# A change to a kernel

A Trainium2 kernel in raw Bass. Each change is traced through the code before it is run; then its result is given, and at the end why.

## The inputs

From the reference program:

~~~python
kernel_name = 'mk_adj_ffn_d2_adj_r2_7f5fae'
~~~

The reference program's inputs, by name, type and shape:

~~~text
x: float32 [4096, 128]
adj: float32 [4096, 4096]
L0_gnn_W: float32 [128, 128]
L0_gnn_B: float32 [128]
L0_ffn_W_ih: float32 [512, 128]
L0_ffn_W_hh: float32 [512, 128]
L0_ffn_b_ih: float32 [512]
L0_ffn_b_hh: float32 [512]
L0_ffn_W_lin: float32 [2, 128]
L0_ffn_b_lin: float32 [2]
L0_ffn_fw_att: float32 [1, 128]
L0_ffn_bw_att: float32 [1, 128]
L1_gnn_neigh_W: float32 [128, 128]
L1_gnn_lin_W: float32 [128, 256]
L1_ffn_ln1_w: float32 [128]
L1_ffn_ln2_w: float32 [128]
L1_ffn_wq: float32 [128, 128]
L1_ffn_wk: float32 [64, 128]
L1_ffn_wv: float32 [64, 128]
L1_ffn_wo: float32 [128, 128]
L1_ffn_router_w: float32 [8, 128]
L1_ffn_w1: float32 [8, 341, 128]
L1_ffn_w2: float32 [8, 128, 341]
L1_ffn_w3: float32 [8, 341, 128]
~~~

## The kernel

This version passes the check below. Parts that the changes do not touch are left out, as marked.

~~~python
import concourse.bass as bass
from concourse import mybir
from contextlib import ExitStack
import numpy as np
F32 = mybir.dt.float32
BF16 = mybir.dt.bfloat16
F16 = mybir.dt.float16
I32 = mybir.dt.int32
ACT = mybir.ActivationFunctionType
ALU = mybir.AluOpType
AX = mybir.AxisListType
RMAX = bass.bass_isa.ReduceOp.max
P = 128
N = 4096
NT = N // P
G = 512
NG = N // G
TPG = G // P
NHEAD, NKV, HD = 4, 2, 32
# ... lines 20 to 27 left out
    def __init__(self, eng, sem, start=0):
        self.eng, self.sem, self.start, self.n = eng, sem, start, 0
# ... lines 30 to 37 left out
class Phase:
    used = []
    def __init__(self, nc, name):
        self.nc, self.name, self.stack = nc, name, ExitStack()
# ... lines 42 to 46 left out
    def sb(self, name, shape, dt=F32):
        return self.stack.enter_context(self.nc.sbuf_tensor(f"{self.name}_{name}", shape, dt))
    def ps(self, name, shape, dt=F32):
        return self.stack.enter_context(self.nc.psum_tensor(f"{self.name}_{name}", shape, dt))
    def sem(self, name):
        s = self.nc.alloc_semaphore(f"{self.name}_{name}")
        Phase.used.append(s)
        return s
# ... lines 55 to 88 left out
def normalise(nc, name, T, src, dst, dst_t, rms_weight=None, eps=1e-5, tiles=NT):
    with Phase(nc, name) as ph:
# ... lines 91 to 101 left out
        def _(dve):
# ... lines 103 to 109 left out
            if rms_weight is None:
                nc.vector.tensor_scalar(var[:, :], mv[:, :, 1], eps, None, ALU.add).then_inc(var_ready, 1)
            else:
                s.done(nc.vector.tensor_tensor(tmp[:, :], mv[:, :, 0], mv[:, :, 0], ALU.mult))
                nc.vector.scalar_tensor_tensor(out=var[:, :], in0=mv[:, :, 1], scalar=eps, in1=tmp[:, :],
                                               op0=ALU.add, op1=ALU.add).then_inc(var_ready, 1)
# ... lines 116 to 122 left out
            for t in range(tiles):
                if rms_weight is None:
                    nc.vector.tensor_scalar(dst[:, t, :], src[:, t, :], mv[:, t, 0:1], inv[:, t:t + 1],
                                            ALU.subtract, ALU.mult).then_inc(rows_ready, 1)
# ... lines 127 to 140 left out
        def _(act):
            act.wait_ge(var_ready, 1)
            nc.scalar.activation(root[:, :], var[:, :], ACT.Sqrt).then_inc(root_ready, 1)
            for g in range(tiles // TPG if dst_t is not None else 0):
                act.wait_ge(transposed, g + 1)
                nc.scalar.copy(dst_t[:, g * G:(g + 1) * G], tp[g % 2][:, :]).then_inc(copied, 1)
def load(nc, name, *pairs):
    with Phase(nc, f"load_{name}") as ph:
# ... lines 149 to 151 left out
        def _(sp):
            for dst, src in pairs:
                sp.dma_start(dst, src).then_inc(loaded, 16)
            sp.wait_ge(loaded, 16 * len(pairs))
# ... lines 156 to 181 left out
LEAD = 4
def lead(eng, *sems):
    for s in sems:
        eng.sem_inc(s, LEAD)
def neighbour_product(nc, T):
    SB = 4
    NP = NT // SB
    NR = 4
    with Phase(nc, "gnn") as ph:
        ring = ph.sb("ring", [P, NR, TPG, SB, P])
        pair = ph.sb("pair", [P, TPG, 2, P])
# ... lines 193 to 203 left out
        units = [(g, p) for g in range(NG) for p in range(NP)]
# ... lines 205 to 239 left out
        def _(act):
            for g in range(NG):
                act.wait_ge(multiplied, (g + 1) * NP)
                nc.scalar.copy(T.agg_t[:, g * G:(g + 1) * G], acc[g % 2][:, :]).then_inc(copied, 1)
# ... lines 244 to 255 left out
        def _(dve):
# ... lines 257 to 281 left out
            for u, (g, p) in enumerate(units):
                prepare(u)
                dve.wait_ge(loaded[u % NR], 16 * (u // NR + 1))
                if p == 0:
                    if g >= 2:
                        dve.wait_ge(counted, g - 1)
                    nc.vector.tensor_tensor(dsum[g % 2][:, :, :, :], ring[:, u % NR, :, 0:2, :],
                                            ring[:, u % NR, :, 2:4, :], ALU.add).then_inc(ring_added, 1)
                else:
# ... lines 291 to 294 left out
                    nc.vector.tensor_tensor(pair[:, :, :, :], ring[:, u % NR, :, 0:2, :],
                                            ring[:, u % NR, :, 2:4, :], ALU.add).then_inc(ring_added, 1)
                    dve.wait_ge(ring_added, u + 1)
                    nc.vector.tensor_tensor(dsum[g % 2][:, :, :, :], dsum[g % 2][:, :, :, :], pair[:, :, :, :],
                                            ALU.add).then_inc(summed, 1)
            dve.wait_ge(counted, NG)
# ... lines 301 to 312 left out
def lstm(nc, T):
# ... lines 314 to 319 left out
    with Phase(nc, "lstm") as ph:
# ... lines 321 to 338 left out
        scale = ph.sb("scale", [P, 2])
# ... lines 340 to 345 left out
        high_ready, low_ready, full_ready = ph.sem("high_ready"), ph.sem("low_ready"), ph.sem("full_ready")
# ... lines 347 to 382 left out
        def _(pe):
# ... lines 384 to 389 left out
            def step(n):
                t, i = divmod(n, P)
                def part(w, g, k):
# ... lines 393 to 395 left out
                pe.wait_ge(high_ready, n + 1)
# ... lines 397 to 403 left out
                part(0, 2, LOW).then_inc(gates_ready, 1)
                part(1, 3, HIGH)
                part(0, 3, LOW).then_inc(gate_o_ready, 1)
# ... lines 407 to 437 left out
        def _(act):
# ... lines 439 to 442 left out
            def step(n):
                t, i = divmod(n, P)
                act.wait_ge(gates_ready, n + 1)
                nc.scalar.activation(tanhs_of_gates, gates[t % 2][:, i, :], ACT.Tanh,
                                     scale=unscale).then_inc(tanhs_ready, 1)
# ... lines 448 to 450 left out
                nc.scalar.activation(tanh_o[:, :], gate_o[t % 2][:, i:i + 1], ACT.Tanh,
                                     scale=unscale).then_inc(tanh_o_ready, 1)
                nc.scalar.activation(tanh_o_beside, gate_o[t % 2][:, i:i + 1], ACT.Tanh,
                                     scale=unscale).then_inc(tanh_o_beside_ready, 1)
                act.wait_ge(c_ready, n + 1)
                nc.scalar.activation(tanh_c, sums[:, 2:3], ACT.Tanh, scale=0.5).then_inc(tanh_c_ready, 1)
# ... lines 457 to 464 left out
            def beside(v):
# ... lines 466 to 478 left out
                if q is not None and r in (7, 12):
# ... lines 480 to 482 left out
                    nc.scalar.activation(sens[:, q % 2, c], sens[:, q % 2, c], ACT.Exp, scale=-2.0).then_inc(sens_ready, 1)
                t = tile_at(v, 12, 0)
                if t is not None:
                    act.wait_ge(transposed, t + 1)
                    nc.scalar.copy(T.xn_t[:, t * P:(t + 1) * P], gate_o[t % 2][:, :]).then_inc(xt_ready, 1)
# ... lines 488 to 494 left out
        def _(dve):
# ... lines 496 to 498 left out
            for g, src in enumerate(GATES):
                cols = slice(src * P, (src + 1) * P)
# ... lines 501 to 511 left out
            nc.vector.tensor_scalar(scale[:, 1:2], scale[:, 0:1], 2.0 ** -13, None, ALU.mult).then_inc(scale_ready, 1)
# ... lines 513 to 523 left out
            nc.vector.memset(h_parts[:, NH - 1, HIGH:HIGH + 1], 0.0).then_inc(high_ready, 1)
            nc.vector.memset(h_parts[:, NH - 1, LOW:LOW + 1], 0.0).then_inc(low_ready, 1)
            dve.wait_ge(minus_one_ready, 1)
            def step(n):
# ... lines 528 to 538 left out
                nc.vector.scalar_tensor_tensor(out=h_parts[:, n % NH, HIGH:HIGH + 1], in0=tanh_o[:, :], scalar=1.0,
                                               in1=tanh_c, op0=ALU.add, op1=ALU.mult).then_inc(high_ready, 1)
                dve.wait_ge(guard_ready, n + 1)
                nc.vector.scalar_tensor_tensor(out=kept, in0=sums_again[:, 2:3].broadcast_to([P, 2]), scalar=0.5,
                                               in1=guard[:, :].broadcast_to([P, 2]), op0=ALU.mult,
                                               op1=ALU.add).then_inc(c_kept, 1)
                dve.wait_ge(high_ready, n + 2)
                dve.wait_ge(tanh_o_beside_ready, n + 1)
                nc.vector.tensor_tensor_scan(out=h_parts[:, n % NH, 2:4], data0=both_tanh[:, :], data1=h_parts[:, n % NH, 0:2],
                                             initial=1.0, op0=ALU.mult, op1=ALU.subtract).then_inc(low_ready, 1)
                dve.wait_ge(c_kept, n + 2)
                nc.vector.reciprocal(tanhs[:, 5:6], tanhs[:, 1:2]).then_inc(inverse_ready, 1)
                nc.vector.scalar_tensor_tensor(out=T.hid_t[:, n:n + 1], in0=tanh_o[:, :], scalar=1.0,
                                               in1=tanh_c, op0=ALU.add, op1=ALU.mult).then_inc(full_ready, 1)
            def beside(v):
# ... lines 554 to 572 left out
                if t is not None:
                    dve.wait_ge(multiplied, (t + 1) * NT)
                    nc.vector.tensor_tensor(T.x[:, t, :], T.x[:, t, :], acc[t % 2][:, :], ALU.add).then_inc(x_added, 1)
# ... lines 576 to 586 left out
                if t is not None:
# ... lines 588 to 590 left out
                    nc.vector.tensor_scalar(var[:, :], mv[:, 1:2], 1e-5, None, ALU.add).then_inc(var_ready, 1)
# ... lines 592 to 597 left out
                if t is not None:
                    dve.wait_ge(shifted_ready, t + 1)
                    nc.vector.tensor_scalar(inv[0][:, :].bitcast(I32), shifted[:, :], -1.0, FIRST_GUESS, ALU.mult,
                                            ALU.add).then_inc(guess_ready, 1)
# ... lines 602 to 630 left out
def add_sequence_sums(nc, T):
    with Phase(nc, "sums") as ph:
# ... lines 633 to 637 left out
        w = ph.sb("w", [P, N])
        inc = ph.sb("inc", [P, N])
        zero = ph.sb("zero", [P, G])
        cols = ph.sb("cols", [P, 6])
# ... lines 642 to 653 left out
        def _(pe):
            pe.wait_ge(ready, 1)
            for g in range(NG):
# ... lines 657 to 662 left out
            for g in range(NG):
# ... lines 664 to 671 left out
        def _(act):
            act.wait_ge(ready, 1)
            for g in range(NG):
# ... lines 675 to 680 left out
        def _(dve):
# ... lines 682 to 686 left out
            s.mark(nc.vector.tensor_scalar(cols[:, 0:2], att[:, :], 0.5, None, ALU.mult))
            s.sync()
            s.mark(nc.vector.tensor_tensor(cols[:, 2:3], cols[:, 0:1], cols[:, 1:2], ALU.subtract))
            nc.vector.tensor_scalar(cols[:, 3:4], cols[:, 0:1], -1.0, None, ALU.mult).then_inc(ready, 1)
            for g in range(NG):
                c = slice(g * G, (g + 1) * G)
                dve.wait_ge(one_ready, g + 1)
                s.done(nc.vector.scalar_tensor_tensor(out=cls[:, :], in0=logit[g % 2][:, 0, :], scalar=blin[:, 0:1],
                                                      in1=one[g % 2][:, :], op0=ALU.add, op1=ALU.is_lt))
# ... lines 696 to 698 left out
                s.done(nc.vector.tensor_tensor_scan(out=inc[:, c], data0=w[:, c], data1=zero[:, :],
                                                    initial=start, op0=ALU.add, op1=ALU.add))
            s.done(nc.vector.tensor_tensor(cols[:, 4:5], inc[:, N - 1:N], cols[:, 1:2], ALU.mult))
            def add_back(g):
                dve.wait_ge(transposed, g + 1)
                o = T.x[:, TPG * g:TPG * (g + 1), :]
                nc.vector.tensor_tensor(o, o, back[g % 2][:, :, :], ALU.add).then_inc(added, 1)
            for g in range(NG):
                c = slice(g * G, (g + 1) * G)
                s.done(nc.vector.scalar_tensor_tensor(out=T.hid_t[:, c], in0=inc[:, c], scalar=cols[:, 2:3],
                                                      in1=T.hid_t[:, c], op0=ALU.mult, op1=ALU.add))
                s.done(nc.vector.scalar_tensor_tensor(out=T.hid_t[:, c], in0=w[:, c], scalar=cols[:, 3:4],
                                                      in1=T.hid_t[:, c], op0=ALU.mult, op1=ALU.add))
                nc.vector.tensor_scalar(T.hid_t[:, c], T.hid_t[:, c], cols[:, 4:5], None,
                                        ALU.add).then_inc(update_ready, 1)
                if g >= 1:
                    add_back(g - 1)
            add_back(NG - 1)
def combine_neighbours(nc, T):
    with Phase(nc, "combine") as ph:
# ... lines 719 to 727 left out
        def _(pe):
            pe.wait_ge(loaded, 16)
            for g in range(NG):
                if g >= 2:
                    pe.wait_ge(added, g - 1)
                for k in range(TPG):
                    c = slice((TPG * g + k) * P, (TPG * g + k + 1) * P)
# ... lines 735 to 738 left out
        def _(dve):
            for g in range(NG):
                dve.wait_ge(multiplied, g + 1)
                for k in range(TPG):
                    t = TPG * g + k
                    last = nc.vector.scalar_tensor_tensor(out=T.x[:, t, :], in0=nb[g % 2][:, k, :],
                                                          scalar=T.deg[:, t:t + 1], in1=T.x[:, t, :],
                                                          op0=ALU.mult, op1=ALU.add)
                last.then_inc(scaled, 1)
                dve.wait_ge(scaled, g + 1)
                o = T.x[:, TPG * g:TPG * (g + 1), :]
                nc.vector.tensor_tensor(o, o, own[g % 2][:, :, :], ALU.add).then_inc(added, 1)
def split_heads(nc, T):
    NQK = NHEAD + NKV
    NB = 4
    with Phase(nc, "heads") as ph:
        wv = ph.sb("wv", [P, NKV * HD])
        cos = [ph.sb(f"cos{i}", [P, G]) for i in range(2)]
# ... lines 757 to 768 stand in the diff
        def stack(n):
            h = units[n][1]
            return T.q_parts[h] if h < NHEAD else T.k_parts[h - NHEAD]
# ... lines 772 to 777 stand in the diff
        def _(sp):
            sp.dma_start(wv[:, :], T.D["wv"]).then_inc(loaded, 16)
            for g in range(NG):
                if g >= 2:
                    sp.wait_ge(turned_by, NQK * (g - 1))
                for quad in range(4):
                    rows = slice(quad * HD, (quad + 1) * HD)
                    sp.dma_start(cos[g % 2][rows, :], T.D["cos"][:, g * G:(g + 1) * G]).then_inc(tables[g % 2], 16)
                    sp.dma_start(sin[g % 2][rows, :], T.D["sin"][:, g * G:(g + 1) * G]).then_inc(tables[g % 2], 16)
        @block.tensor
        def _(pe):
            pe.wait_ge(loaded, 16)
            for n, (g, h) in enumerate(units):
                if n >= 2:
                    pe.wait_ge(turned_by, n - 1)
                x = T.xn_t[:, g * G:(g + 1) * G]
                nc.tensor.matmul(plain[n % 2][:, :], T.wqk[:, h, 0, :], x, start=True, stop=True)
                nc.tensor.matmul(turned[n % 2][:, :], T.wqk[:, h, 1, :], x, start=True, stop=True).then_inc(projected, 1)
                if h == NQK - 1:
                    if g >= 2:
                        pe.wait_ge(v_stored, g - 1)
                    for k in range(TPG):
                        t = TPG * g + k
                        last = nc.tensor.matmul(vp[g % 2][:, k, :], T.xn_t[:, t * P:(t + 1) * P], wv[:, :],
                                                start=True, stop=True)
                    last.then_inc(v_ready, 1)
        @block.vector
        def _(dve):
            for kv in range(NKV):
                nc.vector.memset(T.k_parts[kv][3 * HD:3 * HD + 2, :], MAX_UNIT)
# ... lines 808 to 815 stand in the diff
                    dve.wait_ge(tables[g % 2], (g // 2 + 1) * 8 * 16)
                dve.wait_ge(projected, n + 1)
                if n >= 2:
# ... lines 819 to 854 stand in the diff
        flat_ready, placed, split = ph.sem("flat_ready"), ph.sem("placed"), ph.sem("split")
        block = ph.block()
        def pairs(g):
# ... lines 858 to 863 stand in the diff
        def _(pe):
            lead(pe, scored)
            def flatten(g):
                pe.wait_ge(halves_ready, TPG * (g + 1))
                if g >= 1:
                    pe.wait_ge(placed, g)
                for h in range(NHEAD):
                    for k in range(TPG):
                        last = nc.tensor.transpose(flat[:, h, k * P:(k + 1) * P], halves[g % 2][:, k, h, :],
                                                   T.ident16[:, :])
                last.then_inc(flat_ready, 1)
            for g in range(NG):
                with pe.Fori(0, 2) as two:
                    for half in range(2):
                        for h in range(NHEAD):
                            for c in range(pairs(g)):
                                u = (half * NHEAD + h) * pairs(g) + c
                                at = before(g) + two * (2 * NHEAD * pairs(g)) + u
                                q = (g * TPG + two * 2 + half) * P
                                pe.wait_ge(reduced, LEAD + at - (u + unread(g, u) if u < 3 else 2))
# ... lines 884 to 892 stand in the diff
                                                                .rearrange("p a s -> p (a s)"),
                                                                start=False, stop=True)
                                last.then_inc(scored, 1)
                if g >= 1:
                    flatten(g - 1)
            flatten(NG - 1)
        @block.vector
        def _(dve):
            lead(dve, reduced)
            for g in range(NG):
                with dve.Fori(0, 2) as two:
                    for half in range(2):
                        for h in range(NHEAD):
                            for c in range(pairs(g)):
# ... lines 907 to 912 stand in the diff
                                                     AX.X).then_inc(reduced, 1)
                        done = before(g) + (two * 2 + half + 1) * (NHEAD * pairs(g))
                        tile = two * 2 + half
                        dve.wait_ge(reduced, LEAD + done)
                        nc.vector.tensor_reduce(neg[:, half, :], part[:, half, :, 0:pairs(g)], AX.X, ALU.max,
                                                negate=True).then_inc(neg_ready, 1)
                        dve.wait_ge(neg_ready, g * TPG + tile + 1)
                        if g >= 2:
                            dve.wait_ge(flat_ready, g - 1)
                        nc.vector.tensor_scalar(halves[g % 2][:, bass.ds(tile, 1), :, 0].rearrange("p a h -> p (a h)"),
                                                neg[:, half, :], 1 / MAX_UNIT, None, ALU.mult).then_inc(high_ready, 1)
                        dve.wait_ge(high_ready, g * TPG + tile + 1)
                        nc.vector.scalar_tensor_tensor(
                            out=halves[g % 2][:, bass.ds(tile, 1), :, 1].rearrange("p a h -> p (a h)"),
                            in0=neg[:, half, :], scalar=1 / MAX_UNIT,
                            in1=halves[g % 2][:, bass.ds(tile, 1), :, 0].rearrange("p a h -> p (a h)"),
                            op0=ALU.mult, op1=ALU.subtract).then_inc(halves_ready, 1)
        @block.gpsimd
        def _(pool):
            def part(i):
                return T.v_parts[:, :, :, i * HD:(i + 1) * HD]
            s = Steps(pool, split)
            s.done(nc.gpsimd.tensor_copy(part(0), T.v[:, :, :, :]))
            s.done(nc.gpsimd.tensor_tensor(T.v[:, :, :, :], T.v[:, :, :, :], part(0), ALU.subtract))
            s.done(nc.gpsimd.tensor_copy(part(1), T.v[:, :, :, :]))
# ... lines 938 to 948 stand in the diff
        sc = [ph.ps(f"sc{i}", [P, 2, G]) for i in range(2)]
        heads = [ph.ps(f"heads{h}", [VW, G]) for h in range(NHEAD)]
        exp32 = [T.xn_t[:, i * 2 * G:(i + 1) * 2 * G].rearrange("p (k q) -> p k q", k=2) for i in range(4)]
        high = [ph.sb(f"high{i}", [P, 2, G], F16) for i in range(2)]
        low = [ph.sb(f"low{i}", [P, 2, G], F16) for i in range(2)]
        ot = ph.sb("ot", [VW, NHEAD, G])
        wo = ph.sb("wo", [VW, NHEAD, P + 1])
        inv = ph.sb("inv", [P, 2, NHEAD])
        shift = ph.sb("shift", [P, 1])
        loaded, wo_zeroed, wo_one = ph.sem("loaded"), ph.sem("wo_zeroed"), ph.sem("wo_one")
        scored, exps_ready, multiplied = ph.sem("scored"), ph.sem("exps_ready"), ph.sem("multiplied")
        high_ready, low_ready, shift_ready = ph.sem("high_ready"), ph.sem("low_ready"), ph.sem("shift_ready")
        heads_out, projected = ph.sem("heads_out"), ph.sem("projected")
        inv_ready, head_added, added = ph.sem("inv_ready"), ph.sem("head_added"), ph.sem("added")
        block = ph.block()
        UP = 2 * NHEAD
        def before(g):
            return sum(UP * (k + 1) for k in range(g))
        def queries(u, diag):
            return slice(2 * P if diag and u >= NHEAD else 0, G)
        @block.sync
        def _(sp):
            sp.wait_ge(wo_zeroed, 1)
            for part in range(3):
                sp.dma_start(wo[part * HD:(part + 1) * HD, :, 0:P],
                             T.D["wo"].rearrange("(h d) o -> d h o", d=HD)).then_inc(loaded, 16)
        @block.tensor
        def _(pe):
            lead(pe, multiplied, scored)
            pe.wait_ge(loaded, 3 * 16)
            pe.wait_ge(wo_one, 1)
            def score(g, at, u, tile, diag):
                pr, h = divmod(u, NHEAD)
                c = queries(u, diag)
                pe.wait_ge(exps_ready, LEAD + at - 1)
                for k in range(2):
                    o = sc[u % 2][:, k, c]
                    st = (tile + 2 * pr + k) * P
                    keys = bass.ds(st, P)
                    qs = slice(g * G + c.start, (g + 1) * G)
                    last = nc.tensor.matmul(o, T.k_parts[h // 2][0:3 * HD + 2, keys], T.q_parts[h][0:3 * HD + 2, qs],
# ... lines 990 to 993 left out
                last.then_inc(scored, 1)
            def multiply(g, at, u, tile, diag, first=False):
                pr, h = divmod(u, NHEAD)
                c = queries(u, diag)
                pe.wait_ge(low_ready, LEAD + at + 1)
                for k in range(2):
                    values = T.v_parts[:, bass.ds(tile + 2 * pr + k, 1), h // 2, :].rearrange("p a m -> p (a m)")
                    for part in (high, low):
                        last = nc.tensor.matmul(heads[h][:, c], values, part[u % 2][:, k, c],
                                                start=(first and pr == 0 and k == 0 and part is high),
                                                stop=True, skip_group_check=True)
                last.then_inc(multiplied, 1)
            def project(g, k):
                for h in range(NHEAD):
                    o = sc[k % 2][:, h // 2, (h % 2) * (P + 1):(h % 2 + 1) * (P + 1)]
                    last = nc.tensor.matmul(o, ot[:, h, k * P:(k + 1) * P], wo[:, h, :], start=True, stop=True)
                last.then_inc(projected, 1)
            def two_pairs(g, it, diag=False, first=False):
                at0 = before(g) + it * UP
                for u in range(UP):
                    if first and g >= 1 and u in (2, 4):
                        pe.wait_ge(heads_out, 2 * g)
                        for k in (u - 2, u - 1):
                            pe.wait_ge(exps_ready, LEAD + at0 + k + 1)
# ... lines 1018 to 1026 left out
            for g in range(NG):
                if g >= 1:
                    two_pairs(g, 0, first=True)
                if g >= 2:
                    with pe.Fori(1, g) as it:
                        two_pairs(g, it)
                two_pairs(g, g, diag=True, first=(g == 0))
                for v in range(UP - SKEW, UP):
                    multiply(g, before(g) + g * UP + v, v, g * TPG, True)
            pe.wait_ge(heads_out, 2 * NG)
            for k in range(TPG):
                if k >= 2:
                    pe.wait_ge(added, TPG * (NG - 1) + k - 1)
                project(NG - 1, k)
        @block.scalar
        def _(act):
            lead(act, exps_ready)
# ... lines 1044 to 1046 left out
            def exps(at0, diag):
                for u in range(UP):
                    at = at0 + u
                    c = queries(u, diag)
                    act.wait_ge(scored, LEAD + at + 1)
                    act.wait_ge(low_ready, LEAD + at - 3)
                    exp = nc.scalar.activation(exp32[u % 4][:, :, c], sc[u % 2][:, :, c], ACT.Exp,
                                               bias=shift[:, :], scale=unscale)
                    if u % 2:
                        act.wait_ge(multiplied, LEAD + at - 1)
                        exp = nc.scalar.activation(high[u % 2][:, :, c], sc[u % 2][:, :, c], ACT.Exp,
                                                   bias=shift[:, :], scale=unscale)
                    exp.then_inc(exps_ready, 1)
            for g in range(NG):
                if g >= 1:
                    with act.Fori(0, g) as it:
                        exps(before(g) + it * UP, False)
                exps(before(g) + g * UP, True)
                act.wait_ge(multiplied, LEAD + before(g + 1))
                if g >= 1:
                    act.wait_ge(projected, TPG * g)
                for h in range(2):
                    last = nc.scalar.copy(ot[:, h, :], heads[h][:, :])
# ... lines 1070 to 1077 left out
        def _(dve):
            lead(dve, high_ready, low_ready)
            def add_tile(g, k):
# ... lines 1081 to 1088 left out
                for h in range(NHEAD):
# ... lines 1090 to 1092 left out
                    if h < NHEAD - 1:
                        ins.then_inc(head_added, 1)
                        dve.wait_ge(head_added, (NHEAD - 1) * t + h + 1)
                ins.then_inc(added, 1)
            def split(at0, highs, diag, projection=None):
                for u in range(UP):
# ... lines 1099 to 1101 left out
                    at = at0 + u
                    c = queries(u, diag)
                    dve.wait_ge(exps_ready, LEAD + at + 1)
                    dve.wait_ge(multiplied, LEAD + at - 1)
                    if u % 2 == 0:
                        nc.vector.tensor_copy(high[0][:, :, c], exp32[u % 4][:, :, c]).then_inc(high_ready, 1)
                        dve.wait_ge(high_ready, LEAD + highs + u // 2 + 1)
                    nc.vector.tensor_tensor(low[u % 2][:, :, c], exp32[u % 4][:, :, c], high[u % 2][:, :, c],
                                            ALU.subtract).then_inc(low_ready, 1)
            for g in range(NG):
# ... lines 1112 to 1117 left out
                dve.wait_ge(multiplied, LEAD + before(g + 1))
# ... lines 1119 to 1125 left out
def route(nc, T):
    with Phase(nc, "route") as ph:
# ... lines 1128 to 1170 left out
        def _(act):
            act.wait_ge(less_max_ready, 1)
            nc.scalar.activation(e[:, :, :], logits[:, :, :], ACT.Exp).then_inc(exps_ready, 1)
            for g in range(NG):
                act.wait_ge(transposed, g + 1)
                act.wait_ge(route_zeroed, 1)
                nc.scalar.copy(T.route_t[0:2 * NE, g * G:(g + 1) * G], back[g % 2][:, :]).then_inc(copied, 1)
        @block.vector
        def _(dve):
# ... lines 1180 to 1193 left out
            nc.vector.tensor_tensor(logits[:, :, :], logits[:, :, :], wide(neg[:, :]), ALU.add).then_inc(less_max_ready, 1)
# ... lines 1195 to 1222 left out
            nc.vector.scalar_tensor_tensor(out=parts[:, :, 1, :], in0=hot[:, 0, :, :], scalar=ROUTE_SCALE,
                                           in1=high16[:, :, :], op0=ALU.mult, op1=ALU.subtract).then_inc(weights_ready, 1)
def experts(nc, T, out):
    NC = len(HCH)
    FIRST_AND_OTHERS = (slice(0, 1), slice(1, NE))
    with Phase(nc, "experts") as ph:
# ... lines 1229 to 1232 left out
        scale = ph.sb("scale", [P, 2])
# ... lines 1234 to 1252 left out
        def _(sp):
            with sp.Fori(0, NG) as g:
                sp.wait_ge(added, LEAD + g + 1)
                sp.dma_start(out[bass.ds(g * G, G), :].rearrange("(t p) c -> p t c", p=P),
                             T.x[:, bass.ds(g * TPG, TPG), :]).then_inc(stored, 16)
            sp.wait_ge(stored, 16 * NG)
        @block.tensor
        def _(pe):
# ... lines 1261 to 1263 left out
            def ups(g, b, e):
                pe.wait_ge(weight_ready, LEAD + g * NE + e)
                nc.tensor.matmul(spread[:, :], sel[:, e, :], T.route_t[:, bass.ds(g * G, G)],
                                 start=True, stop=True).then_inc(spread_ready, 1)
                if e == 0:
                    pe.wait_ge(f_low, LEAD + g + 1)
                if e == 1:
                    pe.wait_ge(w_low, 4)
                for c, (h0, hn) in enumerate(HCH):
                    u = NC * e + c
                    pe.wait_ge(hidden_ready, LEAD + g * (NE * NC) + u - 1)
# ... lines 1275 to 1279 left out
            def downs(g, e):
                pe.wait_ge(scaled_ready, LEAD + g * NE + e - 1)
                for c, (h0, hn) in enumerate(HCH):
                    pe.wait_ge(hidden_ready, LEAD + g * (NE * NC) + NC * e + c + 1)
# ... lines 1284 to 1286 left out
            def turn_back(g):
                pe.wait_ge(total_ready, LEAD + (g + 1) * NE)
                pe.wait_ge(added, LEAD + g)
# ... lines 1290 to 1305 left out
        def _(act):
            lead(act, weight_ready, silu_ready, f_high)
            def high_of_f(g, b):
                nc.scalar.activation(f[b][:, 0, :], T.xn_t[:, bass.ds(g * G, G)], ACT.Copy,
                                     scale=scale[:, 0:1]).then_inc(f_high, 1)
            act.wait_ge(scale_ready, 1)
            high_of_f(0, 0)
            for which in FIRST_AND_OTHERS:
                for j, w in enumerate((T.w1, T.w3)):
                    nc.scalar.activation(w13[:, j, 0, which, :], w[:, which, :], ACT.Copy,
                                         scale=scale[:, 1:2]).then_inc(w_high, 1)
            with act.Fori(0, NG // 2) as gg:
                for b in range(2):
                    g = gg * 2 + b
                    for e in range(NE):
                        if e == 2:
                            act.wait_ge(upped, LEAD + g * (NE * NC))
                            high_of_f(g + 1, 1 - b)
                        act.wait_ge(spread_ready, g * NE + e + 1)
                        act.wait_ge(scaled_ready, LEAD + g * NE + e - 1)
                        nc.scalar.copy(weight[e % 2][:, :], spread[:, :]).then_inc(weight_ready, 1)
                        for c, (h0, hn) in enumerate(HCH):
                            u = NC * e + c
                            act.wait_ge(upped, LEAD + g * (NE * NC) + u + 1)
                            act.wait_ge(hidden_ready, LEAD + g * (NE * NC) + u - 1)
                            nc.scalar.activation(act_out[u % 2][0:hn, :], up[u % 2][0][0:hn, :],
                                                 ACT.Silu, scale=unscale[0:hn, 2:3]).then_inc(silu_ready, 1)
        @block.vector
        def _(dve):
# ... lines 1335 to 1347 left out
            def low_of_f(g, b):
                dve.wait_ge(f_high, LEAD + g + 1)
                nc.vector.scalar_tensor_tensor(out=f[b][:, 1, :], in0=T.xn_t[:, bass.ds(g * G, G)], scalar=scale[:, 0:1],
                                               in1=f[b][:, 0, :], op0=ALU.mult, op1=ALU.subtract).then_inc(f_low, 1)
            def add_group(g):
                o = T.x[:, bass.ds(g * TPG, TPG), :].rearrange("p t c -> p (t c)")
                n = T.xn[:, bass.ds(g * TPG, TPG), :].rearrange("p t c -> p (t c)")
                nc.vector.tensor_tensor(o, o, n, ALU.add).then_inc(summed, 1)
                dve.wait_ge(summed, g + 1)
                dve.wait_ge(back_ready, LEAD + g + 1)
                nc.vector.tensor_tensor(o, o, back[:, :, :].rearrange("p t c -> p (t c)"), ALU.add).then_inc(added, 1)
            low_of_f(0, 0)
            for n, which in enumerate(FIRST_AND_OTHERS):
                for j, w in enumerate((T.w1, T.w3)):
                    dve.wait_ge(w_high, 2 * n + j + 1)
                    nc.vector.scalar_tensor_tensor(out=w13[:, j, 1, which, :], in0=w[:, which, :], scalar=scale[:, 1:2],
                                                   in1=w13[:, j, 0, which, :], op0=ALU.mult,
                                                   op1=ALU.subtract).then_inc(w_low, 1)
            with dve.Fori(0, NG // 2) as gg:
                for b in range(2):
                    g = gg * 2 + b
                    def scale_expert(e):
                        dve.wait_ge(downed, LEAD + g * NE + e + 1)
                        dve.wait_ge(weight_ready, LEAD + g * NE + e + 1)
                        dve.wait_ge(total_ready, LEAD + g * NE + e - 1)
                        nc.vector.tensor_tensor(scaled[e % 2][:, :], down[e % 2][:, :], weight[e % 2][:, :],
                                                ALU.mult).then_inc(scaled_ready, 1)
                    for e in range(NE):
                        if e == 3:
                            low_of_f(g + 1, 1 - b)
                        for c, (h0, hn) in enumerate(HCH):
                            u = NC * e + c
                            dve.wait_ge(silu_ready, LEAD + g * (NE * NC) + u + 1)
                            dve.wait_ge(downed, LEAD + g * NE + e - 1)
# ... lines 1382 to 1392 left out
        def _(pool):
            lead(pool, total_ready)
# ... lines 1395 to 1397 left out
            for part in range(2):
                pool.wait_ge(sel_ready, part + 1)
                nc.gpsimd.affine_select(out=sel[:, :, :], in_=sel[:, :, :], compare_op=ALU.not_equal,
                                        fill=1 / ROUTE_SCALE, base=-part * NE, pattern=[[-1, NE], [0, P]],
                                        channel_multiplier=1).then_inc(sel_ready, 1)
            pool.wait_ge(zeroed, 1)
            with pool.Fori(0, NG) as g:
                for e in range(NE):
                    pool.wait_ge(scaled_ready, LEAD + g * NE + e + 1)
                    if e == (NE - 1) % 2:
                        pool.wait_ge(back_ready, LEAD + g)
                    if e == 0:
                        nc.gpsimd.tensor_tensor(total[0][:, :], zero[:, :], scaled[0][:, :],
                                                ALU.add).then_inc(total_ready, 1)
                    else:
                        pool.wait_ge(total_ready, LEAD + g * NE + e)
                        nc.gpsimd.tensor_tensor(total[e % 2][:, :], total[(e - 1) % 2][:, :], scaled[e % 2][:, :],
                                                ALU.add).then_inc(total_ready, 1)
class Tensors:
    pass
def program(nc, D, out):
    T = Tensors()
    Phase.used.clear()
    with ExitStack() as ctx:
        def sb(name, shape, dt=F32):
            return ctx.enter_context(nc.sbuf_tensor(name, shape, dt))
        T.x = sb("x", [P, NT, P])
        T.xn = sb("xn", [P, NT, P])
        T.xn_t = sb("xn_t", [P, N + G])
        T.ident = sb("ident", [P, P])
        T.ones = sb("ones", [P, P])
        T.tiny = sb("tiny", [P, 1])
        T.D = D
        with ExitStack() as first:
            ctx_first = first.enter_context
            T.gnn_w = ctx_first(nc.sbuf_tensor("gnn_w", [P, P], F32))
            T.gnn_b = ctx_first(nc.sbuf_tensor("gnn_b", [P, P], F32))
            T.wih = ctx_first(nc.sbuf_tensor("wih", [P, 4 * P], F32))
            T.whh = ctx_first(nc.sbuf_tensor("whh", [P, 4 * P], F32))
            T.bias_rows = ctx_first(nc.sbuf_tensor("bias_rows", [P, 2, 4 * P], F32))
            T.msg = ctx_first(nc.sbuf_tensor("msg", [P, NT, P], F32))
# ... lines 1439 to 1441 left out
            T.hid_t = ctx_first(nc.sbuf_tensor("hid_t", [P, N], F32))
            lstm(nc, T)
            add_sequence_sums(nc, T)
        prepared = ctx.enter_context(ExitStack())
        def sbp(name, shape, dt=F32):
            return prepared.enter_context(nc.sbuf_tensor(name, shape, dt))
        T.ident16 = sbp("ident16", [P, P], F16)
        T.past_queries = sbp("past_queries", [P, TPG, G], BF16)
        T.future_keys = sbp("future_keys", [P, TPG, G], BF16)
        T.wqk = sbp("wqk", [P, NHEAD + NKV, 2, P])
        T.ln1_w = sbp("ln1_w", [P, P])
        T.score_unscale = sbp("score_unscale", [P, 1])
        with ExitStack() as second:
            def sb2(name, shape, dt=F32):
                return second.enter_context(nc.sbuf_tensor(name, shape, dt))
            T.h = sb2("h", [P, NT, P])
            T.agg_t = sb2("agg_t", [P, N])
            T.deg = sb2("deg", [P, NT])
            T.neigh_w = sb2("neigh_w", [P, P])
            load(nc, "neigh", (T.neigh_w[:, :], D["neigh_w"]))
            normalise(nc, "norm2", T, T.x, T.xn, T.xn_t)
            project_rows(nc, "neigh", T.xn_t, T.neigh_w, T.h)
            neighbour_product(nc, T)
            combine_neighbours(nc, T)
        clear_semaphores(nc)
        normalise(nc, "norm3", T, T.x, T.xn, None)
        with ExitStack() as third:
            def sb3(name, shape, dt=F32):
                return third.enter_context(nc.sbuf_tensor(name, shape, dt))
            with ExitStack() as fourth:
                T.h1 = fourth.enter_context(nc.sbuf_tensor("h1", [P, NT, P], F32))
                normalise(nc, "rms1", T, T.xn, T.h1, T.xn_t, rms_weight=T.ln1_w, eps=1e-6)
            T.q_parts = [sb3(f"q_parts{h}", [3 * HD + 2, N], F16) for h in range(NHEAD)]
            T.k_parts = [sb3(f"k_parts{h}", [3 * HD + 2, N], F16) for h in range(NKV)]
# ... lines 1476 to 1481 stand in the diff
        prepared.close()
        with ExitStack() as fifth:
            T.route_t = fifth.enter_context(nc.sbuf_tensor("route_t", [P, N], F16))
            T.w1, T.w3 = (fifth.enter_context(nc.sbuf_tensor(n, [P, NE, HID], F32)) for n in ("w1", "w3"))
            T.w2 = fifth.enter_context(nc.sbuf_tensor("w2", [P, NE, len(HCH), P], F32))
            T.largest = fifth.enter_context(nc.sbuf_tensor("largest", [P, 3], F32))
            with ExitStack() as sixth:
                T.h2 = sixth.enter_context(nc.sbuf_tensor("h2", [P, NT, P], F32))
                T.ln_w = sixth.enter_context(nc.sbuf_tensor("ln_w2", [P, P], F32))
                load(nc, "ln2", (T.ln_w[:, :], D["ln2"].broadcast_to([P, P])))
                normalise(nc, "rms2", T, T.xn, T.h2, T.xn_t, rms_weight=T.ln_w, eps=1e-6)
            route(nc, T)
            experts(nc, T, out)
def rope_tables():
    inv = 1.0 / 10000.0 ** (np.arange(0, HD, 2, dtype=np.float32) / HD)
    freqs = np.outer(np.arange(N, dtype=np.float32), inv)
    emb = np.concatenate([freqs, freqs], axis=-1)
    cos, sin = np.cos(emb).T, np.sin(emb).T
    sign = np.where(np.arange(HD) < HD // 2, -1.0, 1.0).astype(np.float32)[:, None]
    return np.ascontiguousarray(cos), np.ascontiguousarray(sin * sign)
def adjacency_blocks(adj):
    return np.ascontiguousarray(adj.reshape(NT, P, NT, P).transpose(0, 3, 2, 1)).reshape(NT, P, NT * P)
def layouts(inputs):
# ... lines 1505 to 1507 left out
    cos, sin = rope_tables()
    heads = np.concatenate([a["L1_ffn_wq"], a["L1_ffn_wk"]]).reshape(NHEAD + NKV, HD, P)
    swapped = np.concatenate([heads[:, HD // 2:], heads[:, :HD // 2]], axis=1)
    wqk = np.stack([np.tile(heads, (1, 4, 1)), np.tile(swapped, (1, 4, 1))], axis=1)
    return {
# ... lines 1513 to 1520 left out
        "cos": cos, "sin": sin, "router_w": t(a["L1_ffn_router_w"]),
        "w1": t(a["L1_ffn_w1"]), "w2": t(a["L1_ffn_w2"]), "w3": t(a["L1_ffn_w3"]),
    }
def kernel(**inputs):
# ... lines 1525 to 1530 left out
    out = nc.dram_tensor("out", [N, P], F32, kind="ExternalOutput").ap()
# ... lines 1532 to 1534 left out
~~~

## The check

Each version is built for the chip and then run in the instruction-level simulator with its race detector on. The run must end, and the outputs must be finite and agree with the reference within bounds. A version can fail by a data race, a semaphore race, a deadlock, NaN or inf, wrong values, a read of memory that it has not written, or a refusal by the build. The simulator fills memory that was never written with NaN and refuses most reads of bytes that still belong to an earlier tile.

## Change 1, to the kernel above

~~~diff
--- before.py
+++ after.py
@@ -757,12 +757,15 @@
         sin = [ph.sb(f"sin{i}", [P, G]) for i in range(2)]
         rs = [ph.sb(f"rs{i}", [P, G]) for i in range(2)]
         q = [ph.sb(f"q{i}", [P, G]) for i in range(NB)]
+        kept_keys = [ph.sb(f"kept_keys{kv}", [P, G]) for kv in range(NKV)]
+        dif = [ph.sb(f"dif{kv}", [3 * HD, G]) for kv in range(NKV)]
         plain = [ph.ps(f"plain{i}", [P, G]) for i in range(2)]
         turned = [ph.ps(f"turned{i}", [P, G]) for i in range(2)]
         vp = [ph.ps(f"vp{i}", [P, TPG, NKV * HD]) for i in range(2)]
         loaded, tables = ph.sem("loaded"), [ph.sem("tables0"), ph.sem("tables1")]
         projected, turned_by, q_ready = ph.sem("projected"), ph.sem("turned_by"), ph.sem("q_ready")
         high_ready, low_ready = ph.sem("high_ready"), ph.sem("low_ready")
+        dif_ready, dif_high_ready, dif_low_ready = ph.sem("dif_ready"), ph.sem("dif_high_ready"), ph.sem("dif_low_ready")
         v_ready, v_stored, ones_ready = ph.sem("v_ready"), ph.sem("v_stored"), ph.sem("ones_ready")
         block = ph.block()
         units = [(g, h) for g in range(NG) for h in range(NQK)]
@@ -772,6 +775,16 @@
         def cols(n):
             g = units[n][0]
             return slice(g * G, (g + 1) * G)
+        def values(n):
+            g, h = units[n]
+            return kept_keys[h - NHEAD] if h >= NHEAD and g % 2 == 0 else q[n % NB]
+        def ends_pair(n):
+            return 0 <= n < len(units) and units[n][0] % 2 == 1 and units[n][1] >= NHEAD
+        def pair(n):
+            g, h = units[n]
+            return (g // 2) * NKV + h - NHEAD
+        def pair_cols(n):
+            return slice(units[n][0] // 2 * G, (units[n][0] // 2 + 1) * G)
         def low_rows(n):
             return slice(2 * HD, 3 * HD) if units[n][1] < NHEAD else slice(HD, 2 * HD)
         @block.sync
@@ -808,8 +821,18 @@
             def low(m):
                 rows = low_rows(m)
                 dve.wait_ge(high_ready, m + 1)
-                nc.vector.tensor_tensor(stack(m)[rows, cols(m)], q[m % NB][rows, :], stack(m)[rows, cols(m)],
+                nc.vector.tensor_tensor(stack(m)[rows, cols(m)], values(m)[rows, :], stack(m)[rows, cols(m)],
                                         ALU.subtract).then_inc(low_ready, 1)
+                if ends_pair(m):
+                    kv = units[m][1] - NHEAD
+                    nc.vector.tensor_tensor(dif[kv][:, :], kept_keys[kv][0:3 * HD, :], values(m)[0:3 * HD, :],
+                                            ALU.subtract).then_inc(dif_ready, 1)
+            def low_of_dif(m):
+                if ends_pair(m):
+                    kv = units[m][1] - NHEAD
+                    d = T.d_parts[kv][HD:2 * HD, pair_cols(m)]
+                    dve.wait_ge(dif_high_ready, pair(m) + 1)
+                    nc.vector.tensor_tensor(d, dif[kv][HD:2 * HD, :], d, ALU.subtract).then_inc(dif_low_ready, 1)
             for n, (g, h) in enumerate(units):
                 b = n % 2
                 if h == 0:
@@ -819,36 +842,51 @@
                     dve.wait_ge(q_ready, n - 1)
                 if n >= NB:
                     dve.wait_ge(low_ready, n - NB + 1)
-                nc.vector.tensor_tensor(q[n % NB][:, :], plain[b][:, :], cos[g % 2][:, :], ALU.mult)
+                nc.vector.tensor_tensor(values(n)[:, :], plain[b][:, :], cos[g % 2][:, :], ALU.mult)
                 nc.vector.tensor_tensor(rs[b][:, :], turned[b][:, :], sin[g % 2][:, :], ALU.mult).then_inc(turned_by, 1)
                 if n >= 2:
                     low(n - 2)
-            low(len(units) - 2)
-            low(len(units) - 1)
+                low_of_dif(n - 4)
+            for n in range(len(units) - 2, len(units)):
+                low(n)
+                low_of_dif(n - 2)
+            for n in range(len(units) - 2, len(units)):
+                low_of_dif(n)
         @block.scalar
         def _(act):
             def store_values(g):
                 act.wait_ge(v_ready, g + 1)
                 nc.scalar.copy(T.v[:, TPG * g:TPG * (g + 1), :, :],
                                vp[g % 2][:, :, :].rearrange("p t (k d) -> p t k d", k=NKV)).then_inc(v_stored, 1)
+            def high_of_dif(m):
+                if ends_pair(m):
+                    kv = units[m][1] - NHEAD
+                    act.wait_ge(dif_ready, pair(m) + 1)
+                    nc.scalar.copy(T.d_parts[kv][0:3 * HD, pair_cols(m)], dif[kv][:, :]).then_inc(dif_high_ready, 1)
             for n, (g, h) in enumerate(units):
                 act.wait_ge(q_ready, n + 1)
-                nc.scalar.copy(stack(n)[0:3 * HD, cols(n)], q[n % NB][0:3 * HD, :]).then_inc(high_ready, 1)
+                nc.scalar.copy(stack(n)[0:3 * HD, cols(n)], values(n)[0:3 * HD, :]).then_inc(high_ready, 1)
+                high_of_dif(n - 3)
                 if h == 2 and g >= 1:
                     store_values(g - 1)
+            for n in range(len(units) - 3, len(units)):
+                high_of_dif(n)
             store_values(NG - 1)
         @block.gpsimd
         def _(pool):
             nc.gpsimd.memset(T.v_parts[:, :, :, VW - 1:VW], 1.0).then_inc(ones_ready, 1)
             for n in range(len(units)):
                 pool.wait_ge(turned_by, n + 1)
-                nc.gpsimd.tensor_tensor(q[n % NB][:, :], q[n % NB][:, :], rs[n % 2][:, :], ALU.add).then_inc(q_ready, 1)
+                nc.gpsimd.tensor_tensor(values(n)[:, :], values(n)[:, :], rs[n % 2][:, :], ALU.add).then_inc(q_ready, 1)
 def row_maxima(nc, T):
     with Phase(nc, "maxima") as ph:
         sc = [ph.ps(f"sc{i}", [P, 2, G]) for i in range(3)]
         flat = ph.ps("flat", [2, NHEAD, G], F16)
         part = ph.sb("part", [P, 2, NHEAD, NG // 2])
         neg = ph.sb("neg", [P, 2, NHEAD])
+        positive = [ph.sb(f"positive{i}", [P, G]) for i in range(3)]
+        larger = ph.sb("larger", [P, G])
+        positive_ready = ph.sem("positive_ready")
         halves = [ph.sb(f"halves{i}", [P, TPG, NHEAD, 2], F16) for i in range(2)]
         scored, reduced, neg_ready = ph.sem("scored"), ph.sem("reduced"), ph.sem("neg_ready")
         high_ready, halves_ready = ph.sem("high_ready"), ph.sem("halves_ready")
@@ -858,6 +896,10 @@
             return g // 2 + 1
         def before(g):
             return sum(TPG * NHEAD * pairs(k) for k in range(g))
+        def full(g):
+            return g // 2
+        def full_before(g):
+            return sum(TPG * NHEAD * full(k) for k in range(g))
         def unread(g, u):
             return min((2 * NHEAD * pairs(k) - 1 - u) % 3 for k in (max(g - 1, 0), g))
         @block.tensor
@@ -884,9 +926,12 @@
                                 for k in range(min(2, g + 1 - 2 * c)):
                                     s = 2 * c + k
                                     o = sc[u % 3][:, k, :]
-                                    keys = slice(s * G, (s + 1) * G)
-                                    last = nc.tensor.matmul(o, T.q_parts[h][0:3 * HD, bass.ds(q, P)],
-                                                            T.k_parts[h // 2][0:3 * HD, keys], start=True, stop=(s != g))
+                                    if c < full(g) and k == 0:
+                                        keys = T.d_parts[h // 2][0:3 * HD, c * G:(c + 1) * G]
+                                    else:
+                                        keys = T.k_parts[h // 2][0:3 * HD, s * G:(s + 1) * G]
+                                    last = nc.tensor.matmul(o, T.q_parts[h][0:3 * HD, bass.ds(q, P)], keys,
+                                                            start=True, stop=(s != g))
                                     if s == g:
                                         last = nc.tensor.matmul(o, T.ident16[:, :],
                                                                 T.future_keys[:, bass.ds(two * 2 + half, 1), :]
@@ -907,6 +952,15 @@
                                 u = (half * NHEAD + h) * pairs(g) + c
                                 at = before(g) + two * (2 * NHEAD * pairs(g)) + u
                                 w = min(2, g + 1 - 2 * c)
+                                if c < full(g):
+                                    f = full_before(g) + two * (2 * NHEAD * full(g)) + (half * NHEAD + h) * full(g) + c
+                                    dve.wait_ge(positive_ready, LEAD + f + 1)
+                                    nc.vector.tensor_tensor_reduce(out=larger[:, :], in0=sc[u % 3][:, 1, :],
+                                                                   in1=positive[u % 3][:, :], scale=1.0, scalar=-3e38,
+                                                                   op0=ALU.add, op1=ALU.max,
+                                                                   accum_out=part[:, half, h, c:c + 1]
+                                                                   ).then_inc(reduced, 1)
+                                    continue
                                 dve.wait_ge(scored, LEAD + at + 1)
                                 nc.vector.reduce_max(part[:, half, h, c:c + 1],
                                                      sc[u % 3][:, 0:w, :].rearrange("p a s -> p (a s)"),
@@ -938,11 +992,26 @@
             s.done(nc.gpsimd.tensor_tensor(part(2), T.v[:, :, :, :], part(1), ALU.subtract))
         @block.scalar
         def _(act):
-            for g in range(NG):
+            lead(act, positive_ready)
+            def place(g):
                 act.wait_ge(flat_ready, g + 1)
                 for h in range(NHEAD):
                     last = nc.scalar.copy(T.q_parts[h][3 * HD:3 * HD + 2, g * G:(g + 1) * G], flat[:, h, :])
                 last.then_inc(placed, 1)
+            for g in range(NG):
+                if full(g):
+                    with act.Fori(0, 2) as two:
+                        for half in range(2):
+                            for h in range(NHEAD):
+                                for c in range(full(g)):
+                                    u = (half * NHEAD + h) * pairs(g) + c
+                                    at = before(g) + two * (2 * NHEAD * pairs(g)) + u
+                                    act.wait_ge(scored, LEAD + at + 1)
+                                    nc.scalar.activation(positive[u % 3][:, :], sc[u % 3][:, 0, :],
+                                                         ACT.Relu).then_inc(positive_ready, 1)
+                if g >= 1:
+                    place(g - 1)
+            place(NG - 1)
 def attend(nc, T):
     PROB_SHIFT = 8.0
     with Phase(nc, "attend") as ph:
@@ -1476,6 +1545,8 @@
             T.v_parts = sb3("v_parts", [P, NT, NKV, VW], BF16)
             with ExitStack() as till_attend:
                 T.v = till_attend.enter_context(nc.sbuf_tensor("v", [P, NT, NKV, HD], F32))
+                T.d_parts = [till_attend.enter_context(nc.sbuf_tensor(f"d_parts{h}", [3 * HD, N // 2], F16))
+                             for h in range(NKV)]
                 split_heads(nc, T)
                 row_maxima(nc, T)
             attend(nc, T)
~~~

### Trace

1. The diff, hunk by hunk.
 - `split_heads` names: adds SBUF `kept_keys` (2 × [P,G]) and `dif` (2 × [96,G]), and semaphores `dif_ready`, `dif_high_ready`, `dif_low_ready`.
 - Helpers `values`, `ends_pair`, `pair`, `pair_cols`: even-group keys move from the `q` ring to `kept_keys`.
 - Vector: `low` gains a `dif` subtract, and `low_of_dif` is new, with tail loops.
 - Scalar: `high_of_dif` is new. Pool: works on `values(n)`.
 - `row_maxima`: adds `positive` ×3, `larger`, `positive_ready`, `full`, `full_before`.
 - PE: keys come from `T.d_parts` when `c < full(g) and k == 0`.
 - Vector: `tensor_tensor_reduce` replaces `reduce_max` on full pairs.
 - Scalar: Relu loop before `place`, which is shifted by a group.
 - `program`: `T.d_parts`, 2 × [96,2048] F16.

2. Units and pairs. NQK = 6, NG = 8, 48 units. `ends_pair` holds for units 10, 11, 22, 23, 34, 35, 46, 47. `pair` gives 0, 1, 2, ... 7 in that order. The increments of `dif_ready` and `dif_high_ready` happen in that order, so `pair(m) + 1` is the right count. `pair_cols` gives 0:512 up to 1536:2048, which fills all 2048 columns.

3. Do all `d_parts` bytes get written before PE reads? Rows 0:96 come from `nc.scalar.copy(T.d_parts[kv][0:3 * HD, ...])`. Rows 32:64 are then replaced by dif minus its high part. This matches the key layout high, low, high. In the loop `low_of_dif` reaches unit 43. The tail calls cover 44, 45, then 46, 47. `high_of_dif` reaches 44 in its loop and 45 to 47 after. Every pair is covered, and negative n stops at `0 <= n`.

4. Can `low_of_dif` deadlock? For m = 10, Vector waits at n = 14 for `dif_high_ready` 1. Scalar does that at its n = 13, after `q_ready` 14, which Pool gives after `turned_by` 14. Vector issued that at its n = 13. `dif_ready` 1 came at Vector n = 12. `store_values(g - 1)` needs PE only to finish the previous group. No circular wait arises.

5. Are the inputs of `dif` complete? For m = 10, `low(10)` waits `high_ready` 11, which Scalar raises after `q_ready` 11, so Pool's sum in `q[2]` is complete. `kept_keys[0]` was finished at unit 4. Both inputs are SBUF and start at partition 0. In `low_of_dif` both start at partition 32, one quadrant.

6. Is `q` rewritten too early? `dif` for unit 10 reads `q[2]` at Vector n = 12. Unit 14 writes `q[2]`, after `dve.wait_ge(low_ready, n - NB + 1)`, value 11. That counts `low(10)`, which stands just before the `dif` subtract. `q_ready` 13 proves only the Vector multiply of unit 12, also earlier. No semaphore therefore proves the `dif` read complete. What stands is engine order: reader and writer are both Vector instructions, with the multiplies of unit 13 and `low(11)` between. The Trainium skill describes the Vector queue as strict FIFO and the pipeline flush after each op; its measured same-engine hazard is a read after a write, not this direction. A later instruction's write should not overtake the earlier instruction's read, though the explicit `low_ready` wait leaves doubt about the detector's strictness. Pool touches `q[2]` only after `turned_by` 15, raised by a Vector op behind the `dif`.

7. `kept_keys[0]` for unit 16 is written after `low_ready` 13, counting `low(12)`, issued at n = 14 and later than the `dif` at n = 12. Scalar's read of unit 4 is long closed by `high_ready`. `dif[0]` is rewritten at unit 22's `low`. Scalar's read of it is closed by `dif_high_ready` 1, and the Vector read at n = 14 is followed by later completed `low_ready` counts.

8. Full pairs. g = 0, 1: full 0. g = 2, 3: 1. g = 7: 3. For `c < g // 2`, s is at most g − 1, so no masked matmul falls in a full pair. PE puts (even − odd) in bank 0 of `sc[u % 3]` and odd in bank 1. Relu(a − b) + b equals max(a, b). The max over 512 columns equals the old maximum over 1024, except for rounding. It feeds a softmax shift. Whether F16 holds the difference depends on scaling left out; it is at most twice a key's magnitude.

9. Counts of `positive_ready`. For g = 2: `full_before` 0, 8 units per trip of `two`, 16 in all. g = 3 starts at 16, g = 4 at 32, g = 7 at 16·(1+1+2+2+3) = 144, last f = 191. Scalar increments in the same half, h, c order, and `lead(act, positive_ready)` supplies the 4.

10. Could `positive[u % 3]` be overwritten before it is read? Scalar waits `scored` for unit `at`. PE scored it after the reduce of the previous user of `sc[u % 3]`. For u ≥ 3, g = 2: `reduced` ≥ LEAD + at − 2, so unit at − 3 is complete. For u < 3, `unread` covers the last use of the slot in the earlier trip. `positive` uses the same index, so the same chain covers it.

11. PSUM. `sc` is 2 banks each, 6 in all, and `flat` is 4096 bytes, 2 banks: 8. Scalar reads bank 0 and Vector later reads bank 1, after `positive_ready`. PE returns only after `reduced`, which follows both reads. The new Vector op has one PSUM tensor input.

12. `larger` is written by each reduce, with no wait that covers the previous write inside a tile; nothing reads it. Both writes are Vector instructions on one FIFO, so this rests on engine order as in step 6. `part` is read only after `dve.wait_ge(reduced, LEAD + done)`, and both branches increment `reduced` once.

13. Is the `place` shift safe? At g = 2 Scalar does its Relus, then `place(1)`. PE does `flatten(1)` after group 2's scores and waits `placed` 1, raised by `place(0)` in Scalar's group 1. Group 2's Relus need no flatten of group 2. The last `place(7)` meets `flatten(7)`. No cycle.

14. Space. Tensors alive in `split_heads` come to about 142 KiB with `d_parts`, and the phase's about 28 KiB, well below 208. The signature of `tensor_tensor_reduce` is not shown; its arguments are consistent with an elementwise op followed by a max accumulator.

15. Weighing. No certain fault was found. Riskiest is the `dif` read of `q[m % NB]` against the multiply four units later, with the rewriting of `larger` beside it. Both are ordered only by the Vector FIFO; `dve.wait_ge(low_ready, n - NB + 1)` stops one instruction short. Cross-engine accesses are closed by `dif_high_ready`, `positive_ready` and `reduced`. The forecast is a pass, with a data race report as the main alternative.

Verdict before the run: it passes the check (chance of passing: 68 in 100).

### Result

The version failed with a data race.

~~~text
RaceCondition: Single-core race (core 0)
WRITE(heads_q2) without proper synchronization with prior op READ(heads_q2) which is DVE instruction #37334, but this WRITE is only synchronized with DVE instructions through #37333.
Prior Instruction I-178973 : DVE TensorTensor out=[dt.float32@heads_dif0_set:[[512, 96], [1, 512]]] in=[dt.float32@heads_kept_keys0_set:[[512, 96], [1, 512]], dt.float32@heads_q2_set:[[512, 96], [1, 512]]] op=AluOpType.subtract  update:S[heads_dif_ready]++1
Current Instruction I-178985 : DVE TensorTensor wait:S[heads_low_ready]>=11 out=[dt.float32@heads_q2_set:[[512, 128], [1, 512]]] in=[dt.float32@heads_plain0_set:[[512, 128], [1, 512]], dt.float32@heads_cos0_set:[[512, 128], [1, 512]]] op=AluOpType.mult 
~~~

## Trying a fix

Step 6 found this fault. The prior READ #37334 is the `dif` subtract of unit 10; the current WRITE of `heads_q2` is unit 14's multiply, whose `low_ready` 11 proves Vector only through #37333, `low(10)`. The subtract must precede `low`'s counted instruction. Step 12's `larger` has the same uncounted reuse and needs three slots.

~~~diff
--- before.py
+++ after.py
@@ -822,10 +822,10 @@
                 rows = low_rows(m)
                 dve.wait_ge(high_ready, m + 1)
-                nc.vector.tensor_tensor(stack(m)[rows, cols(m)], values(m)[rows, :], stack(m)[rows, cols(m)],
-                                        ALU.subtract).then_inc(low_ready, 1)
                 if ends_pair(m):
                     kv = units[m][1] - NHEAD
                     nc.vector.tensor_tensor(dif[kv][:, :], kept_keys[kv][0:3 * HD, :], values(m)[0:3 * HD, :],
                                             ALU.subtract).then_inc(dif_ready, 1)
+                nc.vector.tensor_tensor(stack(m)[rows, cols(m)], values(m)[rows, :], stack(m)[rows, cols(m)],
+                                        ALU.subtract).then_inc(low_ready, 1)
             def low_of_dif(m):
                 if ends_pair(m):
@@ -886,5 +886,5 @@
         neg = ph.sb("neg", [P, 2, NHEAD])
         positive = [ph.sb(f"positive{i}", [P, G]) for i in range(3)]
-        larger = ph.sb("larger", [P, G])
+        larger = [ph.sb(f"larger{i}", [P, G]) for i in range(3)]
         positive_ready = ph.sem("positive_ready")
         halves = [ph.sb(f"halves{i}", [P, TPG, NHEAD, 2], F16) for i in range(2)]
@@ -956,5 +956,5 @@
                                     f = full_before(g) + two * (2 * NHEAD * full(g)) + (half * NHEAD + h) * full(g) + c
                                     dve.wait_ge(positive_ready, LEAD + f + 1)
-                                    nc.vector.tensor_tensor_reduce(out=larger[:, :], in0=sc[u % 3][:, 1, :],
+                                    nc.vector.tensor_tensor_reduce(out=larger[u % 3][:, :], in0=sc[u % 3][:, 1, :],
                                                                    in1=positive[u % 3][:, :], scale=1.0, scalar=-3e38,
                                                                    op0=ALU.add, op1=ALU.max,
~~~

`low_ready` 11 now counts an instruction behind the `dif` read, so unit 14 is ordered after it; no count changes. Each `larger` slot is reused along `reduced`, `scored`, `positive_ready`, the chain that already guards `sc[u % 3]`, for 4 KiB more per partition. What remains is hidden behind the first stop: the semantics of `tensor_tensor_reduce`, the F16 range of the differences, and the maxima's rounding. These make a pass likely but not sure. Chance of passing: 77 in 100.

The patched version passed the check.

The run confirms that the patched version meets the check; it was not run on a chip. The patch cures the fault: `low_ready` 11 now covers the `dif` read. No wait is added and no part of the change is given up, only 4 KiB per partition. "must precede" and "needs three slots" are too strong: a wait on `dif_ready`, or one on `reduced` for `larger`, would also order the reuse. Neither hunk was tested alone.

## Why change 1 failed

The rule comes from the message: a later write on the Vector engine must be synchronized with the earlier read by a wait or an explicit drain that covers it; queue order alone is not accepted. Before the change the same wait sufficed, because `low` was the last reader of the slot.

A chip would very likely be unharmed (not run). The Trainium skill describes the Vector queue as strict FIFO.

The trace in hindsight. Step 6 found the exact pair and value, and wrote that "No semaphore therefore proves the `dif` read complete". It then assumed "engine order" would satisfy the check. The code gave a warning: the kernel before the change already spends a `low_ready` wait on the reuse of `q`, whose last reader and first rewriter are both Vector instructions, and elsewhere uses `dve.wait_ge(ring_added, u + 1)` between two Vector ops, there for a read after a write. Step 6 also left out the `dif` subtract of unit 11 among the ops between.

Step 12 made the same assumption for `larger`. For g = 2, full pairs sit at alternate u. Unit `at` leads back through `positive_ready` and `scored` to `reduced` of at most LEAD + at − 2, completing units through at − 3 at best, while the previous write of `larger` inside a tile was unit at − 2. A second report there was likely, but no run showed it. In the patched version three slots by `u % 3` have a previous user that the chain covers.

Step 7's conclusion on `kept_keys` and `dif` holds: at n = 24, `low_ready` 21 covers the read made at n = 14. Step 15 ranked the right place but forecast a pass.

To carry over. When a change adds a reader of a ring slot behind the instruction whose semaphore frees that slot, recount whether the reuse wait covers the new reader, even if reader and rewriter share the Vector queue, because this race detector does not accept queue order.
